# A change to a kernel

A Trainium2 kernel in Tile for eight cores. Each change is traced through the code before it is run; then its result is given, and at the end why.

## The inputs

From the reference program:

~~~python
kernel_name = 'mk_adj_preln_d2_adj_r2_e06740'
~~~

The reference program's inputs, by name, type and shape, before any split over the cores:

~~~text
x: bfloat16 [16, 512, 256]
adj: bfloat16 [16, 512, 512]
nodemask: bfloat16 [16, 512]
L0_gnn_Wq_w: bfloat16 [256, 256]
L0_gnn_Wq_b: bfloat16 [256]
L0_gnn_Wk_w: bfloat16 [256, 256]
L0_gnn_Wk_b: bfloat16 [256]
L0_gnn_Wv_w: bfloat16 [256, 256]
L0_gnn_Wv_b: bfloat16 [256]
L1_gnn_Wqk: bfloat16 [256, 512]
L1_gnn_Wv: bfloat16 [256, 256]
~~~

## The kernel

This version passes the check below.

~~~python
from contextlib import ExitStack
import concourse.bass as bass
from concourse import mybir
from concourse.libnrt import (
    PhysicalAddress,
    get_dma_mask_from_physical,
    logical_to_physical_core_id,
)
from concourse.masks import make_identity
BF = mybir.dt.bfloat16
F32 = mybir.dt.float32
ACT = mybir.ActivationFunctionType
ALU = mybir.AluOpType
AX = mybir.AxisListType
ENG = mybir.EngineType
NB = 2
N = 512
D = 256
T = 4
P = 128
PIECES = [
    [(0, 0, 128), (1, 0, 128), (2, 0, 128), (3, 0, 128)],
    [(0, 0, 128), (1, 0, 128), (2, 0, 128), (3, 0, 128)],
]
def input_shard_spec():
    ax = ("core_a", "core_b", "hbm")
    return {
        "x": (ax, None, None),
        "adj": (ax, None, None),
        "nodemask": (ax, None),
    }
def kernel(tc, ins, outs):
    nc = tc.nc
    out = outs[0]
    with (
        tc.sbuf_pool(name="const", bufs=1) as cp,
        tc.sbuf_pool(name="big", bufs=1) as bp,
        tc.sbuf_pool(name="work", bufs=2) as wp,
        tc.psum_pool(name="ptr", bufs=2) as ptr,
        tc.psum_pool(name="pmm", bufs=3) as pmm,
        tc.psum_pool(name="pv", bufs=1) as pv,
        tc.psum_pool(name="psm", bufs=1) as psm,
    ):
        nc.scalar.preload_act_table_set("natural_log_exp_and_others")
        xs, aT = [], []
        for b in range(NB):
            xs.append(bp.tile([P, T, D], BF, name=f"x{b}"))
            aT.append(bp.tile([P, T, N], BF, name=f"aT{b}"))
        wq = cp.tile([P, 2, D], BF, name="wq")
        wk = cp.tile([P, 2, D], BF, name="wk")
        wv = cp.tile([P, 2, D], BF, name="wv")
        wT = cp.tile([P, 4, D], BF, name="wT")
        g1 = cp.tile([P, 2, D], BF, name="g1")
        wv1 = cp.tile([P, 2, D], BF, name="wv1")
        bq = cp.tile([P, 2], BF, name="bq")
        bvb = cp.tile([P, D], BF, name="bvb")
        bvp = cp.tile([P, 2], BF, name="bvp")
        mask = cp.tile([P, NB, T], BF, name="mask")
        def load_x(b):
            nc.sync.dma_start(out=xs[b][:], in_=ins["x"][b].rearrange("(t p) d -> p t d", t=T))
        def load_adj(b):
            nc.sync.dma_start_transpose(out=aT[b][:], in_=ins["adj"][b])
        ones = cp.tile([P, P], BF, name="ones")
        nc.vector.memset(ones[:], 1.0)
        for hf in range(2):
            nc.sync.dma_start(out=xs[0][:, 2 * hf:2 * hf + 2], in_=ins["x"][0].rearrange("(t p) d -> p t d", t=T)[:, 2 * hf:2 * hf + 2])
        nc.sync.dma_start(out=wq[:], in_=ins["L0_gnn_Wq_w"][:, :].rearrange("(b p) d -> p b d", p=P))
        nc.sync.dma_start(out=wk[:], in_=ins["L0_gnn_Wk_w"][:, :].rearrange("(b p) d -> p b d", p=P))
        nc.sync.dma_start(out=wv[:], in_=ins["L0_gnn_Wv_w"][:, :].rearrange("(b p) d -> p b d", p=P))
        load_x(1)
        nc.sync.dma_start(out=wv1[:], in_=ins["L1_gnn_Wv"][:, :].rearrange("(p b) o -> p b o", b=2))
        load_adj(0)
        nc.sync.dma_start_transpose(out=wT[:], in_=ins["L1_gnn_Wqk"][:, :])
        load_adj(1)
        nc.gpsimd.dma_start(out=bq[:], in_=ins["L0_gnn_Wq_b"][:].rearrange("(b p) -> p b", p=P))
        nc.gpsimd.dma_start(out=bvp[:], in_=ins["L0_gnn_Wv_b"][:].rearrange("(b p) -> p b", p=P))
        nc.gpsimd.dma_start(out=bvb[:], in_=ins["L0_gnn_Wv_b"][:].unsqueeze(0).to_broadcast([P, D]))
        cmat = cp.tile([P, 2, D], BF, name="cmat")
        nc.vector.memset(cmat[:], -1.0 / D)
        ident = cp.tile([P, P], F32, name="ident")
        make_identity(nc, ident[:])
        for o in range(2):
            blk = cmat[:, o, o * P:(o + 1) * P]
            nc.gpsimd.affine_select(out=blk, in_=blk, compare_op=ALU.not_equal, fill=1.0 - 1.0 / D, base=0, pattern=[[-1, P]], channel_multiplier=1)
        mcol = cp.tile([P, 2], BF, name="mcol")
        nc.gpsimd.memset(mcol[:, 0:1], 1.0 / D)
        nc.gpsimd.memset(mcol[:, 1:2], -1.0 / D)
        nc.gpsimd.dma_start(out=mask[:], in_=ins["nodemask"][:, :].rearrange("b (t p) -> p b t", t=T))
        identb = cp.tile([P, P], BF, name="identb")
        make_identity(nc, identb[:])
        eps = cp.tile([P, 1], F32, name="eps")
        nc.vector.memset(eps[:], 1e-5)
        onesf = cp.tile([P, P], F32, name="onesf")
        nc.gpsimd.memset(onesf[:], 1.0)
        vs = [cp.tile([P, T, D + 2], BF, name=f"vs{b}") for b in range(NB)]
        for b in range(NB):
            nc.gpsimd.memset(vs[b][:, :, D:D + 1], 1.0)
        maskf = cp.tile([P, NB, T], F32, name="maskf")
        mscale = cp.tile([P, NB, T], F32, name="mscale")
        mine = [bp.tile([P, T, D], BF, name=f"mine{b}") for b in range(NB)]
        recv = [[bp.tile([P, 7, D], BF, name=f"recv{b}{c}") for c in range(len(PIECES[b]))] for b in range(NB)]
        def mine_t(b, t):
            return mine[b][:, t, :]
        G = cp.tile([P, 2, 2, P], BF, name="G")
        u = cp.tile([P, 4], F32, name="u")
        wvT = cp.tile([P, 2, D + 2], BF, name="wvT")
        def warm(n):
            pw = psm.tile([P, P], F32, tag="sm", name="pwarm")
            for _ in range(n):
                nc.tensor.matmul(pw[:], ones[:], ones[:])
        def prep0():
            pg = pmm.tile([P, 2, D], F32, tag="mm", name="pg")
            for a in range(2):
                for o in range(2):
                    nc.tensor.matmul(pg[:, a, :], wq[:, o, a::2], wk[:, o, :], start=o == 0, stop=o == 1)
            nc.scalar.copy(G[:], pg[:].rearrange("p a (k b) -> p a b k", b=2))
        def prepv():
            pw = pmm.tile([P, 2, D], F32, tag="mm", name="pw")
            for a in range(2):
                for o in range(2):
                    nc.tensor.matmul(pw[:, a, :], wv[:, o, a::2], cmat[:, o, :], start=o == 0, stop=o == 1)
            return pw
        def prepm(pw):
            pm = psm.tile([P, 6], F32, tag="sm", name="pwm")
            for a in range(2):
                for o in range(2):
                    nc.tensor.matmul(pm[:, a:a + 1], wv[:, o, a::2], mcol[:, 0:1], start=o == 0, stop=o == 1)
            for a in range(2):
                for o in range(2):
                    nc.tensor.matmul(pm[:, 2 + a:3 + a], wk[:, o, a::2], bq[:, o:o + 1], start=o == 0, stop=o == 1)
            for o in range(2):
                nc.tensor.matmul(pm[:, 4:6], bvp[:, o:o + 1].to_broadcast([P, P]), mcol[:], start=o == 0, stop=o == 1)
            nc.scalar.copy(wvT[:, :, :D], pw[:])
            nc.scalar.copy(u[:], pm[:, 2:])
            nc.scalar.copy(wvT[:, :, D], pm[:, :2])
        def prep1b():
            pg = pmm.tile([P, 2, D], F32, tag="mm", name="pg1")
            for a in range(2):
                for o in range(2):
                    nc.tensor.matmul(pg[:, a, :], wT[:, o, a::2], wT[:, 2 + o, :], start=o == 0, stop=o == 1)
            nc.scalar.copy(g1[:].rearrange("p a (c j) -> p a j c", c=2), pg[:].rearrange("p a (j c) -> p a j c", c=2))
        def tiles(shape, dt, name):
            return [bp.tile(shape, dt, name=f"{name}{b}") for b in range(NB)]
        hna = tiles([P, T, D], BF, "hna")
        hTa = tiles([P, N, 2], BF, "hTa")
        xb = tiles([P, T, D + 2], F32, "xb")
        yT = tiles([P, 2, N], BF, "yT")
        pr = tiles([P, T, N], BF, "pr")
        x1 = tiles([P, T, D], F32, "x1")
        x1c = [bp.tile([P, T, D], BF, name="x1c0"), bp.tile([P, T, D + 2], BF, name="x1c1")]
        mx1 = cp.tile([P, T], F32, name="mx1")
        xd = bp.tile([P, T, 2, P], BF, name="xd")
        hTb = [bp.tile([P, T, 2, P], BF, name="hTb0"), bp.tile([P, N, 2], BF, name="hTb1")]
        hm = tiles([P, T, D], BF, "hm")
        qs = tiles([P, T, D], F32, "qs")
        wl = tiles([P, T], F32, "wl")
        mv = tiles([P, T, 2], F32, "mv")
        rs = [[bp.tile([P, T], F32, name=f"rs{k}{b}") for b in range(NB)] for k in range(2)]
        ssq = tiles([P, T], F32, "ssq")
        neg = tiles([P, T], F32, "neg")
        mr = tiles([P, T], F32, "mr")
        msr = tiles([P, T], F32, "msr")
        for b in range(NB):
            nc.gpsimd.memset(xb[b][:, :, D:D + 1], 0.0)
        bvc = cp.tile([P, D], F32, name="bvc")
        def stats(b, ts):
            sts = []
            for t in ts:
                st = wp.tile([P, 6], F32, name="st", bufs=8)
                nc.vector.bn_stats(st[:], xs[b][:, t, :])
                sts.append(st)
            for t, st in zip(ts, sts):
                nc.vector.bn_aggr(mv[b][:, t, :], st[:])
        def rstd(b, t0, t1):
            nc.scalar.activation(rs[0][b][:, t0:t1], mv[b][:, t0:t1, 1], ACT.Ln, bias=eps[:])
            nc.scalar.activation(rs[0][b][:, t0:t1], rs[0][b][:, t0:t1], ACT.Exp, scale=-0.5)
        def norm(b, t):
            nc.vector.tensor_scalar(hna[b][:, t, :], xs[b][:, t, :], mv[b][:, t, 0:1], rs[0][b][:, t:t + 1], ALU.subtract, ALU.mult)
        exs = {}
        def trans(hn, half):
            ph = ptr.tile([P, 2 * P], F32, tag="tr", name="ph")
            for k in range(2):
                nc.tensor.transpose(ph[:, k * P:(k + 1) * P], hn[:, 2 * half + k, :D].bitcast(F32), ident[:])
            return ph
        def trans_all(hn):
            ph = ptr.tile([P, N], F32, tag="tr", name="ph")
            for t in range(T):
                nc.tensor.transpose(ph[:, t * P:(t + 1) * P], hn[:, t, :D].bitcast(F32), ident[:])
            return ph
        def relu(hT, ph, half, eng):
            dst = hT[:, half * 2 * P:(half + 1) * 2 * P, :] if half is not None else hT[:]
            dst = dst.rearrange("p n a -> p (n a)")
            if eng == "a":
                nc.scalar.activation(dst, ph[:].bitcast(BF), ACT.Relu)
            else:
                nc.vector.tensor_scalar(dst, ph[:].bitcast(BF), 0.0, 0.0, ALU.max, ALU.add)
        def negate(b):
            nc.gpsimd.tensor_scalar(neg[b][:], mv[b][:, :, 0], -1.0, 0.0, ALU.mult, ALU.add)
        def center_x(b):
            for t in range(T):
                nc.gpsimd.tensor_scalar(xb[b][:, t, :D], xs[b][:, t, :], neg[b][:, t:t + 1], 1.0, ALU.add, ALU.mult)
        def bias_center():
            nc.gpsimd.tensor_scalar(bvc[:], bvb[:], u[:, 3:4], 1.0, ALU.add, ALU.mult)
        def mean_x(b):
            nc.gpsimd.tensor_copy(xb[b][:, :, D + 1], mv[b][:, :, 0])
        def masks():
            nc.gpsimd.tensor_copy(maskf[:], mask[:])
            nc.gpsimd.tensor_scalar(mscale[:], mask[:], 1.0 / 16.0, 0.0, ALU.mult, ALU.add)
        def proj_y(b, bb):
            py = pmm.tile([P, N], F32, tag="mm", name="py")
            for a in range(2):
                nc.tensor.matmul(py[:], G[:, a, bb, :], hTa[b][:, :, a], start=a == 0, stop=a == 1)
            nc.scalar.activation(yT[b][:, bb, :], py[:], ACT.Identity, bias=u[:, bb:bb + 1])
        def proj_y_halves(b):
            for half in range(2):
                py = pmm.tile([P, 2, N // 2], F32, tag="mm", name=f"py{half}")
                cols = slice(half * N // 2, (half + 1) * N // 2)
                for bb in range(2):
                    for a in range(2):
                        nc.tensor.matmul(py[:, bb, :], G[:, a, bb, :], hTa[b][:, cols, a], start=a == 0, stop=a == 1)
                for bb in range(2):
                    nc.scalar.activation(yT[b][:, bb, cols], py[:, bb, :], ACT.Identity, bias=u[:, bb:bb + 1])
        def proj_v(b, half):
            pvv = pv.tile([P, 2, D], F32, tag=f"v2{half}", name="pvv")
            for k in range(2):
                t = half * 2 + k
                for a in range(2):
                    nc.tensor.matmul(pvv[:, k, :], hTa[b][:, t * P:(t + 1) * P, a], wvT[:, a, :D], start=a == 0, stop=a == 1)
            nc.vector.tensor_tensor(vs[b][:, half * 2:half * 2 + 2, :D], pvv[:], bvc[:].unsqueeze(1).to_broadcast([P, 2, D]), ALU.add)
        def proj_vm(b):
            pvm = psm.tile([P, T], F32, tag="sm", name="pvm")
            for t in range(T):
                for a in range(2):
                    nc.tensor.matmul(pvm[:, t:t + 1], hTa[b][:, t * P:(t + 1) * P, a], wvT[:, a, D:D + 1], start=a == 0, stop=a == 1)
            nc.scalar.activation(vs[b][:, :, D + 1], pvm[:], ACT.Identity, bias=u[:, 2:3])
        def score(b, s, c):
            if c == 0:
                exs[b, s] = wp.tile([P, 2, N], BF, name="ex")
            tk = 2 * s + c
            ps = pmm.tile([P, N], F32, tag="mm", name="ps")
            for a in range(2):
                nc.tensor.matmul(ps[:], hTa[b][:, tk * P:(tk + 1) * P, a], yT[b][:, a, :], start=a == 0, stop=a == 1)
            nc.scalar.activation(exs[b, s][:, c], ps[:], ACT.Exp)
        def weights(b, s):
            nc.vector.tensor_tensor(pr[b][:, 2 * s:2 * s + 2], exs[b, s][:], aT[b][:, 2 * s:2 * s + 2], ALU.mult)
        def attend(b, t, pool=pmm, tag="mm"):
            po = pool.tile([P, D + 2], F32, tag=tag, name="po")
            for tk in range(T):
                nc.tensor.matmul(po[:], pr[b][:, tk, t * P:(t + 1) * P], vs[b][:, tk, :], start=tk == 0, stop=tk == T - 1)
            return po
        def recip(po):
            rd = wp.tile([P, 1], F32, name="rd", bufs=6)
            nc.vector.reciprocal(rd[:], po[:, D:D + 1])
            return rd
        def parity(ap):
            return ap.rearrange("p (c j) -> p j c", c=2)
        def paired(ap):
            return ap.rearrange("p (j c) -> p j c", c=2)
        def residual0(t, po, prev):
            rd = recip(po)
            if prev:
                mean0(*prev)
            nc.vector.scalar_tensor_tensor(parity(x1c[0][:, t, :]), paired(po[:, :D]), rd[:], paired(xb[0][:, t, :D]), ALU.mult, ALU.add)
            return t, po, rd
        def mean0(t, po, rd):
            nc.vector.scalar_tensor_tensor(mx1[:, t:t + 1], po[:, D + 1:D + 2], rd[:], xb[0][:, t, D + 1:D + 2], ALU.mult, ALU.add)
        def restore0(t):
            nc.gpsimd.tensor_scalar(paired(x1[0][:, t, :]), parity(x1c[0][:, t, :]), mx1[:, t:t + 1], 1.0, ALU.add, ALU.mult)
        def residual(t, po, rd):
            nc.vector.scalar_tensor_tensor(x1c[1][:, t, :], po[:], rd[:], xb[1][:, t, :], ALU.mult, ALU.add)
        def restore(t):
            nc.gpsimd.tensor_scalar(x1[1][:, t, :], x1c[1][:, t, :D], x1c[1][:, t, D + 1:D + 2], 1.0, ALU.add, ALU.mult)
        def flip():
            nc.sync.dma_start_transpose(out=xd[:].rearrange("p t c n -> p (t c) n"), in_=x1c[0][:].rearrange("p t d -> p (t d)"))
        def relu_flip(half):
            nc.vector.tensor_scalar(hTb[0][:, 2 * half:2 * half + 2], xd[:, 2 * half:2 * half + 2], 0.0, 0.0, ALU.max, ALU.add)
        def hT1(b, t, a):
            return hTb[1][:, t * P:(t + 1) * P, a] if b else hTb[0][:, t, a, :]
        def square(b, t):
            sq = wp.tile([P, D], BF, name="sq")
            nc.scalar.activation(sq[:], x1c[b][:, t, :D], ACT.Square, accum_out=ssq[b][:, t:t + 1])
        def scales_act(b):
            r = rs[1][b]
            nc.scalar.activation(r[:], ssq[b][:], ACT.Ln, bias=eps[:], scale=1.0 / D)
            nc.scalar.activation(r[:], r[:], ACT.Exp, scale=-0.5)
        def scales_mul(b):
            nc.vector.tensor_tensor(mr[b][:], rs[1][b][:], maskf[:, b, :], ALU.mult)
            nc.gpsimd.tensor_tensor(msr[b][:], rs[1][b][:], mscale[:, b, :], ALU.mult)
        def masked(b, t):
            nc.vector.tensor_scalar(hm[b][:, t, :], x1c[b][:, t, :D], 0.0, mr[b][:, t:t + 1], ALU.max, ALU.mult)
        def proj_q(b, half):
            pq = pmm.tile([P, 2, D], F32, tag="mm", name="pq")
            for k in range(2):
                t = half * 2 + k
                for a in range(2):
                    nc.tensor.matmul(pq[:, k, :], hT1(b, t, a), g1[:, a, :], start=a == 0, stop=a == 1)
            dst = qs[b][:, half * 2:half * 2 + 2, :]
            if b:
                dst = dst.rearrange("p k (j c) -> p k c j", c=2)
                nc.scalar.copy(dst, pq[:].rearrange("p k (c j) -> p k c j", c=2))
            else:
                nc.scalar.copy(dst, pq[:])
        def agg(b, t, pool=pmm, tag="mm"):
            pa = pool.tile([P, D], F32, tag=tag, name="pagg")
            for tj in range(T):
                nc.tensor.matmul(pa[:], aT[b][:, tj, t * P:(t + 1) * P], hm[b][:, tj, :], start=tj == 0, stop=tj == T - 1)
            return pa
        def weigh(b, t, pa):
            junk = wp.tile([P, D], BF, name="junk")
            nc.vector.scalar_tensor_tensor(junk[:], qs[b][:, t, :], msr[b][:, t:t + 1], pa[:], ALU.mult, ALU.mult, accum_out=wl[b][:, t:t + 1])
        def proj_v2(b, half):
            pvh = pv.tile([P, 2, D], F32, tag=f"v2{half}", name="pvh")
            for k in range(2):
                t = 2 * half + k
                for a in range(2):
                    nc.tensor.matmul(pvh[:, k, :], hT1(b, t, a), wv1[:, a, :], start=a == 0, stop=a == 1)
            return [pvh[:, 0, :], pvh[:, 1, :]]
        def soft_max(b):
            mx = wp.tile([P, 1], BF, name="mx")
            nc.vector.tensor_reduce(mx[:], wl[b][:], AX.X, ALU.max)
            return mx
        def soft_bcast(mx):
            pm = psm.tile([P, P], F32, tag="sm", name="pm")
            nc.tensor.matmul(pm[:], mx[:].to_broadcast([P, P]), identb[:])
            return pm
        def soft1(b, pm):
            gm = wp.tile([P, 1], F32, name="gm")
            nc.vector.tensor_reduce(gm[:], pm[:], AX.X, ALU.max, negate=True)
            es = wp.tile([P, T], F32, name="es")
            sm = wp.tile([P, 1], F32, name="sm1")
            nc.scalar.activation(es[:], wl[b][:], ACT.Exp, bias=gm[:], accum_out=sm[:])
            return es, sm
        def soft_total(sm):
            pt = psm.tile([P, 1], F32, tag="sm", name="ptot")
            nc.tensor.matmul(pt[:], onesf[:], sm[:])
            return pt
        def soft_inv(pt):
            ri = wp.tile([P, 1], F32, name="ri")
            nc.vector.reciprocal(ri[:], pt[:])
            return ri
        def soft_scale(es, ri):
            nc.vector.tensor_scalar(es[:], es[:], ri[:], 0.0, ALU.mult, ALU.add)
        def final(b, v2, es, t):
            nc.vector.scalar_tensor_tensor(mine_t(b, t), v2[t], es[:, t:t + 1], x1[b][:, t, :], ALU.mult, ALU.add)
        def ship(cc, sems, b, own1):
            for arm in tc.SwitchCoreId([ENG.Pool, ENG.SP], n=256):
                rank = arm.logical % 8
                base = arm.logical - rank
                zero = logical_to_physical_core_id(base, arm.node_id_4)
                if rank:
                    pa = PhysicalAddress.from_phys(zero, node_id=arm.node_id_4)
                    for c, (t, lo, hi) in enumerate(PIECES[b]):
                        cc.remote_dma(
                            recv[b][c][lo:hi, rank - 1], mine[b][lo:hi, t], remote_sem=sems[c], pid=pa.pnc, routing_id=pa.rid,
                            dma_engine_mask=get_dma_mask_from_physical(arm.pa.phys, zero),
                        )
                else:
                    total = 0
                    for r in range(1, 8):
                        src = logical_to_physical_core_id(base + r, arm.node_id_4)
                        total += bin(get_dma_mask_from_physical(src, zero)).count("1")
                    cc.wait_entry_barrier(synchronizes=[recv[b][c][lo:hi] for c, (t, lo, hi) in enumerate(PIECES[b])])
                    dst = out[:, :, :].rearrange("(r b) (t p) d -> b p r t d", b=NB, t=T)[b]
                    def own(h):
                        nc.sync.dma_start(out=dst[:, 0, 2 * h:2 * h + 2], in_=mine[b][:, 2 * h:2 * h + 2])
                    for c, (t, lo, hi) in enumerate(PIECES[b]):
                        if c == 0:
                            own(0)
                        if c == own1:
                            own(1)
                        got = recv[b][c][lo:hi]
                        cc.wait_inc(sems[c], total, acquire=[got])
                        nc.sync.dma_start(out=dst[lo:hi, 1:, t], in_=got)
        with ExitStack() as stack:
            stack.enter_context(tc.manual_schedule(engines={ENG.PE, ENG.Activation, ENG.DVE, ENG.Pool}))
            warm(31)
            stats(0, (0, 1))
            rstd(0, 0, 2)
            stats(0, (2, 3))
            rstd(0, 2, 4)
            prep0()
            norm(0, 0)
            norm(0, 1)
            ph = trans(hna[0], 0)
            norm(0, 2)
            norm(0, 3)
            sts = [wp.tile([P, 6], F32, name=f"sx{t}") for t in range(T)]
            nc.vector.bn_stats(sts[0][:], xs[1][:, 0, :])
            relu(hTa[0], ph, 0, "a")
            pw = prepv()
            ph = trans(hna[0], 1)
            prepm(pw)
            negate(0)
            center_x(0)
            bias_center()
            relu(hTa[0], ph, 1, "v")
            for t in (1, 2, 3):
                nc.vector.bn_stats(sts[t][:], xs[1][:, t, :])
            for t in range(T):
                nc.vector.bn_aggr(mv[1][:, t, :], sts[t][:])
            proj_y_halves(0)
            negate(1)
            rstd(1, 0, T)
            proj_v(0, 0)
            for t in (2, 3):
                norm(1, t)
            proj_v(0, 1)
            for t in (0, 1):
                nc.gpsimd.tensor_scalar(hna[1][:, t, :], xs[1][:, t, :], neg[1][:, t:t + 1], rs[0][1][:, t:t + 1], ALU.add, ALU.mult)
            mean_x(0)
            masks()
            score(0, 0, 0)
            score(0, 0, 1)
            weights(0, 0)
            score(0, 1, 0)
            score(0, 1, 1)
            weights(0, 1)
            proj_vm(0)
            ph = trans_all(hna[1])
            relu(hTa[1], ph, None, "a")
            prep1b()
            center_x(1)
            mean_x(1)
            prev = None
            for t in range(T):
                po = attend(0, t)
                prev = residual0(t, po, prev)
                if t:
                    restore0(t - 1)
            flip()
            mean0(*prev)
            restore0(3)
            for t in range(3):
                square(0, t)
            proj_y(1, 0)
            square(0, 3)
            proj_y(1, 1)
            proj_v(1, 0)
            proj_v(1, 1)
            proj_vm(1)
            scales_act(0)
            scales_mul(0)
            cc = stack.enter_context(tc.collective(
                replica_groups=[list(range(8))],
                shared_outs=[recv[b][c][lo:hi] for b in range(NB) for c, (t, lo, hi) in enumerate(PIECES[b])],
                sems=sum(map(len, PIECES)),
            ))
            for half in range(2):
                for t in (2 * half, 2 * half + 1):
                    masked(0, t)
                if half == 0:
                    relu_flip(0)
                    relu_flip(1)
            for s in range(2):
                score(1, s, 0)
                score(1, s, 1)
                weights(1, s)
            for half in range(2):
                proj_q(0, half)
            for t in range(T):
                pa = agg(0, t)
                weigh(0, t, pa)
            po0 = attend(1, 0)
            po1 = attend(1, 1)
            rd0 = recip(po0)
            mx = soft_max(0)
            residual(0, po0, rd0)
            restore(0)
            pm = soft_bcast(mx)
            rd1 = recip(po1)
            es0, sm0 = soft1(0, pm)
            nc.gpsimd.tensor_tensor(es0[:], es0[:], rs[1][0][:], ALU.mult)
            square(1, 0)
            residual(1, po1, rd1)
            restore(1)
            square(1, 1)
            po2 = attend(1, 2)
            po3 = attend(1, 3, ptr, "tr")
            rd2 = recip(po2)
            residual(2, po2, rd2)
            square(1, 2)
            pt = soft_total(sm0)
            rd3 = recip(po3)
            ri = soft_inv(pt)
            residual(3, po3, rd3)
            v20 = proj_v2(0, 0)
            ph = trans(x1c[1], 0)
            v20 += proj_v2(0, 1)
            nc.gpsimd.tensor_scalar(es0[:], es0[:], ri[:], 1.0, ALU.mult, ALU.mult)
            square(1, 3)
            scales_act(1)
            final(0, v20, es0, 0)
            relu(hTb[1], ph, 0, "v")
            ph = trans(x1c[1], 1)
            relu(hTb[1], ph, 1, "v")
            nc.vector.tensor_tensor(mr[1][:], rs[1][1][:], maskf[:, 1, :], ALU.mult)
            for t in range(2):
                masked(1, t)
            for t in (2, 3):
                nc.scalar.activation(hm[1][:, t, :], x1c[1][:, t, :D], ACT.Relu, scale=mr[1][:, t:t + 1])
            nc.vector.tensor_tensor(msr[1][:], rs[1][1][:], mscale[:, 1, :], ALU.mult)
            final(0, v20, es0, 1)
            final(0, v20, es0, 2)
            final(0, v20, es0, 3)
            for half in range(2):
                proj_q(1, half)
            for t in range(T):
                pa = agg(1, t, ptr, "tr") if t % 2 else agg(1, t)
                weigh(1, t, pa)
            v21 = proj_v2(1, 0)
            pm = soft_bcast(soft_max(1))
            ship(cc, cc.sems[:len(PIECES[0])], 0, 1)
            restore(2)
            restore(3)
            v21 += proj_v2(1, 1)
            vr = [wp.tile([P, D], F32, name=f"vr{t}") for t in range(2)]
            for t in range(2):
                nc.scalar.mul(vr[t][:], v21[t], rs[1][1][:, t:t + 1])
            es1, sm1 = soft1(1, pm)
            pt = soft_total(sm1)
            esr = wp.tile([P, T], F32, name="esr")
            nc.vector.tensor_tensor(esr[:], es1[:], rs[1][1][:], ALU.mult)
            sv = [wp.tile([P, D], F32, name=f"sv{t}") for t in range(T)]
            for t in range(T):
                if t < 2:
                    nc.scalar.mul(sv[t][:], vr[t][:], es1[:, t:t + 1])
                else:
                    nc.scalar.mul(sv[t][:], v21[t], esr[:, t:t + 1])
            ri = soft_inv(pt)
            for t in range(T):
                nc.vector.scalar_tensor_tensor(mine_t(1, t), sv[t][:], ri[:], x1[1][:, t, :], ALU.mult, ALU.add)
            ship(cc, cc.sems[len(PIECES[0]):], 1, 0)
~~~

## The check

Each version is built for the chip and then run in the instruction-level simulator with its race detector on. The run must end, and the outputs must be finite and agree with the reference within bounds. A version can fail by a data race, a semaphore race, a deadlock, NaN or inf, wrong values, a read of memory that it has not written, or a refusal by the build. The simulator fills memory that was never written with NaN and refuses most reads of bytes that still belong to an earlier tile. Tile gives a tile its slot at its first write; tiles of one tag take their slots in the order in which the code first writes them, while other ready work may be reordered; a deadlock over slots is found when the kernel is built.

## Change 1, to the kernel above

~~~diff
--- before.py
+++ after.py
@@ -120,7 +120,7 @@
                 for o in range(2):
                     nc.tensor.matmul(pw[:, a, :], wv[:, o, a::2], cmat[:, o, :], start=o == 0, stop=o == 1)
             return pw
-        def prepm(pw):
+        def prepm():
             pm = psm.tile([P, 6], F32, tag="sm", name="pwm")
             for a in range(2):
                 for o in range(2):
@@ -130,9 +130,11 @@
                     nc.tensor.matmul(pm[:, 2 + a:3 + a], wk[:, o, a::2], bq[:, o:o + 1], start=o == 0, stop=o == 1)
             for o in range(2):
                 nc.tensor.matmul(pm[:, 4:6], bvp[:, o:o + 1].to_broadcast([P, P]), mcol[:], start=o == 0, stop=o == 1)
-            nc.scalar.copy(wvT[:, :, :D], pw[:])
+            return pm
+        def evac_v(pw, pm):
             nc.scalar.copy(u[:], pm[:, 2:])
             nc.scalar.copy(wvT[:, :, D], pm[:, :2])
+            nc.scalar.copy(wvT[:, :, :D], pw[:])
         def prep1b():
             pg = pmm.tile([P, 2, D], F32, tag="mm", name="pg1")
             for a in range(2):
@@ -212,14 +214,14 @@
                 nc.tensor.matmul(py[:], G[:, a, bb, :], hTa[b][:, :, a], start=a == 0, stop=a == 1)
             nc.scalar.activation(yT[b][:, bb, :], py[:], ACT.Identity, bias=u[:, bb:bb + 1])
         def proj_y_halves(b):
+            py = [pmm.tile([P, N], F32, tag="mm", name=f"py{bb}") for bb in range(2)]
             for half in range(2):
-                py = pmm.tile([P, 2, N // 2], F32, tag="mm", name=f"py{half}")
                 cols = slice(half * N // 2, (half + 1) * N // 2)
                 for bb in range(2):
                     for a in range(2):
-                        nc.tensor.matmul(py[:, bb, :], G[:, a, bb, :], hTa[b][:, cols, a], start=a == 0, stop=a == 1)
-                for bb in range(2):
-                    nc.scalar.activation(yT[b][:, bb, cols], py[:, bb, :], ACT.Identity, bias=u[:, bb:bb + 1])
+                        nc.tensor.matmul(py[bb][:, cols], G[:, a, bb, :], hTa[b][:, cols, a], start=a == 0, stop=a == 1)
+            nc.scalar.activation(yT[b][:, 0, :], py[0][:], ACT.Identity, bias=u[:, 0:1])
+            nc.vector.tensor_scalar(yT[b][:, 1, :], py[1][:], u[:, 1:2], 0.0, ALU.add, ALU.add)
         def proj_v(b, half):
             pvv = pv.tile([P, 2, D], F32, tag=f"v2{half}", name="pvv")
             for k in range(2):
@@ -389,11 +391,12 @@
             relu(hTa[0], ph, 0, "a")
             pw = prepv()
             ph = trans(hna[0], 1)
-            prepm(pw)
+            pm = prepm()
             negate(0)
             center_x(0)
+            relu(hTa[0], ph, 1, "a")
+            evac_v(pw, pm)
             bias_center()
-            relu(hTa[0], ph, 1, "v")
             for t in (1, 2, 3):
                 nc.vector.bn_stats(sts[t][:], xs[1][:, t, :])
             for t in range(T):
~~~

### Trace

1. The hunks in order.
 - `prepm()` loses its argument `pw`, drops the copy into `wvT[:, :, :D]`, and returns `pm` (pool `psm`, tag "sm", bufs=1).
 - `evac_v(pw, pm)` is new: three ScalarE copies, into `u`, `wvT[:, :, D]`, then `wvT[:, :, :D]`.
 - `proj_y_halves`: two tiles `py0`, `py1` of [P, 512] F32 (one 2 KiB bank each, pool `pmm`, tag "mm", bufs=3) are taken ahead of the half loop. Each now holds one `bb` with both column halves. The evacuation is one ScalarE activation and one VectorE `tensor_scalar` of full width.
 - Schedule: `pm = prepm()`; the second relu moves from VectorE to ScalarE, before `evac_v`; `bias_center` follows.

2. Names. `pm` in the schedule is bound by `pm = prepm()` and read by `evac_v(pw, pm)`. Later `pm = soft_bcast(mx)` rebinds it after its last use. Inside `proj_y_halves`, `py` is a list and `py[bb][:, cols]` indexes an F32 [P, 512] tile with `cols` = 0:256 and 256:512. `half * N // 2` evaluates as 0 and 256, then (half+1)*512//2 = 256 and 512. The names and bounds close.

3. Who writes `u` and `wvT` before reads. `u` is written by `nc.scalar.copy(u[:], pm[:, 2:])` in `evac_v`. Its first reader in program order is `bias_center()` on Pool, `u[:, 3:4]`, which stands after `evac_v`. Next come `proj_y_halves` with `u[:, 0:1]` and `u[:, 1:2]`, then `proj_vm` with `u[:, 2:3]`. `wvT[:, :, :D]` is first read by `proj_v(0, 0)`, after `evac_v`. `wvT[:, :, D]` is read by `proj_vm`. Column D+1 of `wvT` (shape D+2) is never read: `wvT[:, a, D:D + 1]` stops before it. Tile derives the dependencies from that order, so every read has a prior writer.

4. `manual_schedule` over PE, Activation, DVE, Pool: each engine keeps program order. Is there a cycle among engines at the changed place?
 - ACT order: relu(half 0), relu(half 1), copy u, copy wvT D, copy wvT :D, then py0 activation, then `rstd(1)`.
 - PE order: `trans(hna[0], 0)`, `prepv`, `trans(…, 1)`, `prepm`, then py matmuls.
 - relu(half 1) on ACT waits for trans 1, which waits on `norm(0, 2)`, `norm(0, 3)` on DVE. Those wait for `rstd(0, 2, 4)` on ACT, which is earlier. No ACT instruction after the relu is needed by trans 1, so there is no loop.
 - DVE order: norms, bn_stats sts[0], bn_stats 1–3, bn_aggr, then the py1 `tensor_scalar`, then the `proj_v` add. Previously relu 1 sat on DVE before bn_stats; removing it takes away no wait other than its own.
 - `bias_center` on Pool comes after `negate(0)` and `center_x(0)`; it waits for u on ACT. Pool then does `negate(1)`, which waits for bn_aggr on DVE. DVE's `proj_v` add waits for `bvc` from Pool. None of these is upstream of ACT's copies.

5. Slots in `pmm`, tag "mm", 3 slots. First writes in order: pg (prep0), pw (prepv), py0, py1, then ps for score. pg takes slot 0, pw slot 1, py0 slot 2, py1 slot 0, the first ps slot 1.
 - py1's first write waits for pg's release, that is `nc.scalar.copy(G[:], …)`, which stands earlier on ACT. The first G-reading matmul into py0 already needs that copy.
 - ps #1 waits for the release of pw, whose last reader is the third copy in `evac_v`, on ACT before the py0 activation.
 - Is the first-write order kept? The half loop writes py[0] (bb=0) before py[1] (bb=1) in half 0, matching creation order. ps #2 and ps #3 take the slots freed by the py0 activation and by the DVE `tensor_scalar` on py1. DVE has bn_stats and bn_aggr, fed by loads, then that instruction, fed by the py1 matmuls on PE and the copy into `u` on ACT, both earlier. No slot cycle.

6. Slot of `psm` "sm", bufs=1: pwarm, then pwm, then pvm in `proj_vm`. pm's readers are the first two copies of `evac_v`, on ACT before the activation in `proj_vm`. PE reaches `proj_vm` after the scores, so pvm waits only on earlier ACT work. Pool `ptr` has 2 slots: ph half 0, ph half 1, both read by ACT relus now. The third, `trans_all(hna[1])`, needs ph 0 released, which is earlier. Closed.

7. Accumulation groups in a bank. In py0, half 0 runs a=0 with `start=True` on columns 0–255, a=1 with stop. Then py1's group runs. Then half 1 starts in py0 on columns 256–511 with `start=True`. The Trainium skill's PSUM page says `first_mm` clears the has_written bits over the whole 2 KiB bank but leaves the data. Does this destroy columns 0–255? That group had finished with a=1, and nothing accumulates onto it afterwards, so the data remains. Two open groups never coexist in one bank: each pair a=0, a=1 is adjacent in its bank. The result is whole.

8. Does half 0's matmul begin before half 1's relu? `hTa[b][:, cols, a]` for cols 0:256 was written by relu(half 0): `hT[:, 0:256, :]`. For 256:512 it is written by relu(half 1). Both are earlier in program order and tracked. Engine order permits PE half 0 to run ahead. The evacuations now wait for both halves, no cycle since relu 1 on ACT precedes the py0 activation.

9. Legality of the VectorE evacuation. `tensor_scalar(yT[b][:, 1, :], py[1][:], u[:, 1:2], 0.0, ALU.add, ALU.add)`: one tensor input from PSUM, an F32 [P,1] pointer scalar in SBUF, an immediate 0.0, output BF16 in SBUF [P, 512]. It computes py + u1 + 0, equal to Identity with that bias. The pointer and immediate mix matches `nc.vector.tensor_scalar(es[:], es[:], ri[:], 0.0, ALU.mult, ALU.add)`. All starts are partition 0. Values match: `yT[:, bb]` gets G_bb against all columns plus `u[:, bb]`, as before.

10. The relu on ACT: `nc.scalar.activation(dst, ph[:].bitcast(BF), ACT.Relu)`, dst is hTa[:, 256:512, :] flattened to 512, ph [P, 256] F32 viewed as 512 BF. The same form reads ph for half 0. A bf16 read of PSUM at element alignment is legal on ScalarE. Relu is in the exp sets as filler per the Trainium skill's ScalarE page, and the function was already used on ACT here.

11. Bank conflict: ACT reads py0 and DVE reads py1 in different slots, hence different banks. `evac_v` reads pw and pm on ACT alone. PE's py1 half-0 group and ACT's read of py0 do not share a bank, since py0 and py1 are in different slots. PE's half-1 write to py1 and the DVE read are ordered by the tile's dependency.

12. PSUM total: the pools are unchanged: ptr 2, pmm 3, pv 2 tags, psm 1, eight banks. The py tiles are still 2 KiB. SBUF adds nothing.

13. The riskiest new access is the second `start=True` in py0's bank after its first columns are complete; it closes because only bits are cleared and the pair (a=0, a=1) is never split. Slot rotation closes by py0, py1 being first written in creation order with three slots. The forecast is that the version passes.

Verdict before the run: it passes the check (chance of passing: 94 in 100).

### Result

The version passed the check.

## Why change 1 passed

A near version read memory that it had not written, or went out of bounds:

~~~text
concourse.bass_interp.WorkerFailure: Worker process crashed during simulation: 1 (exit code 1), 2 (exit code 1), 3 (exit code 1), 4 (exit code 1), 5 (exit code 1), 6 (exit code 1), 7 (exit code 1), 8 (exit code 1)
Worker 1 raised RuntimeError: Attempt to read data for sbuf tensor u_188 (id: 42) accessed memory that's uninitialized
(The other workers' errors are in this exception's `raised`, and on stderr.)
~~~

From that version to this one:

~~~diff
--- before.py
+++ after.py
@@ -395,7 +395,7 @@
             negate(0)
             center_x(0)
-            bias_center()
             relu(hTa[0], ph, 1, "a")
             evac_v(pw, pm)
+            bias_center()
             for t in (1, 2, 3):
                 nc.vector.bn_stats(sts[t][:], xs[1][:, t, :])
~~~

The weak place is the first read of `u`. Its only writer, `nc.scalar.copy(u[:], pm[:, 2:])`, used to run inside `prepm`, ahead of `bias_center()`. The change moves that copy into `evac_v`, which is called later, so each reader of `u` must be called after `evac_v`. The version here writes `evac_v(pw, pm)` and then `bias_center()`, whose line reads `u[:, 3:4]`.

The near version called `bias_center()` before `evac_v`. Tile builds dependencies from program order, so that read had no earlier writer to wait for; Pool read bytes of `u` still unwritten, and the run stopped with "sbuf tensor u_188 ... accessed memory that's uninitialized". The message names the tensor but not the reading instruction; the diff supplies it: the call of `bias_center` is the only line that moves, from before `evac_v` to after it, and the version with the move passed. The deciding rule, a read depends only on writes traced before it, comes from the language and the code; the message shows its breach.

The remaining readers, `proj_y_halves`, `proj_vm` and `proj_y`, all come after `evac_v`. The second `start=True` in a `py` bank is harmless: per the Trainium skill's PSUM page the flag clears bits over the bank but not data, and the earlier columns were already complete.

The trace in hindsight. The forecast was right. Step 3 decided it: it names the write of `u` in `evac_v` and finds `bias_center()` placed after it, exactly the line the near version lacked in that position. Steps 5, 6 and 7 recount correctly: `pg`, `pw`, `py0` fill three slots, `py1` takes the first again, the first `ps` the second; `pwm` is freed by two copies; each a=0, a=1 pair is unsplit in its bank. The line that step 9 cites as a precedent stands in `soft_scale`, which the kernel never calls, so it was no evidence that the operand mix builds and runs. The result settles the slots at the build, and in the simulator the mixed pointer and immediate operands of the new `tensor_scalar` and the repeated `start=True`; a chip was not run. No step rested on left-out lines.

To carry over. When a change moves the write of a shared constant tile into a later helper, list every reader of that tile, other engines' included, and confirm each is called after the new place of the write.
